# A change to a kernel

A Trainium2 kernel in raw Bass. Each change is traced through the code before it is run; then its result is given, and at the end why.

## The inputs

The reference program's inputs, by name, type and shape:

~~~text
x: float32 [8, 56, 56, 256]
L0_conv_qkv_w: float32 [768, 256]
L0_conv_qkv_b: float32 [768]
L0_conv_lepe_w: float32 [256, 1, 3, 3]
L0_conv_lepe_b: float32 [256]
L0_conv_out_w: float32 [256, 256]
L0_conv_out_b: float32 [256]
L1_conv_wg: float32 [3, 3, 256]
L1_conv_wg1: float32 [3, 3, 256]
L1_conv_g_gamma: float32 [256]
L1_conv_g_beta: float32 [256]
L1_conv_g_mean: float32 [256]
L1_conv_g_var: float32 [256]
L1_conv_g1_gamma: float32 [256]
L1_conv_g1_beta: float32 [256]
L1_conv_g1_mean: float32 [256]
L1_conv_g1_var: float32 [256]
L1_conv_out_gamma: float32 [256]
L1_conv_out_beta: float32 [256]
L1_conv_out_mean: float32 [256]
L1_conv_out_var: float32 [256]
L2_conv_w_qkv: float32 [256, 768]
L2_conv_b_qkv: float32 [768]
L2_conv_w_g1: float32 [256, 64]
L2_conv_b_g1: float32 [64]
L2_conv_w_g2: float32 [64, 2]
L2_conv_b_g2: float32 [2]
L2_conv_dw_kernel: float32 [3, 3, 1, 256]
L2_conv_dw_bias: float32 [256]
L2_conv_w_proj: float32 [256, 256]
L2_conv_b_proj: float32 [256]
L3_conv_w: float32 [3, 3, 256, 256]
~~~

## The kernel

This version passes the check below. Parts that the changes do not touch are left out, as marked.

~~~python
from contextlib import ExitStack
import numpy as np
import concourse.bass as bass
from concourse import mybir
ALU = mybir.AluOpType
ACT = mybir.ActivationFunctionType
AX = mybir.AxisListType
F32 = mybir.dt.float32
# ... lines 9 to 14 stand in the diff
N = H * W
PW = W + 2
PN = (H + 2) * PW
TAPS = 9
# ... lines 19 to 21 left out
R0, S0 = 7, 8
REG0, TOK0 = R0 * R0, S0 * S0
TOPK = 4
HD = 32
# ... lines 26 to 31 stand in the diff
REG2, TOK2 = R2 * R2, S2 * S2
KEYS2 = TOPK * TOK2
HK2 = 2 * TOK2
SCALE2 = float(C // 8) ** -0.5
# ... lines 36 to 44 left out
    def __init__(self, sem, per, credit=0):
        self.sem, self.per, self.credit = sem, per, credit
    def at(self, img, k):
        return self.sem, img * self.per + (k + self.credit)
def build_blocks(nc, x, w0_qkv, b0_qkv, w0_lepe, b0_lepe, w0_out, b0_out,
# ... lines 50 to 53 left out
    with ExitStack() as ctx:
        stages = []
        def sb(name, shape, dt=F32):
            return ctx.enter_context(nc.sbuf_tensor(name, shape, dt))
        def dram(name, shape, dt=F32):
            return nc.dram_tensor(name, shape, dt, kind="Internal").ap()
        def stage(name, per, credit=0):
            stages.append(Stage(ctx.enter_context(nc.semaphore(name)), per, credit))
            return stages[-1]
        q_dram = dram("q_dram", [P, REG0, 2, TOK0])
        k_dram = dram("k_dram", [P, REG0, 2, TOK0])
        v_dram = dram("v_dram", [REG0, TOK0, C])
        q2_dram = dram("q2_dram", [P, REG2, 2, TOK2])
        k2_dram = dram("k2_dram", [P, REG2, 2, TOK2])
        v2_dram = dram("v2_dram", [REG2, TOK2, C])
# ... lines 69 to 71 left out
        bank = ctx.enter_context(nc.psum_tensor("bank", [P, 8, 512], F32))
# ... lines 73 to 75 left out
        att = sb("att", [P, 2, N])
# ... lines 77 to 80 left out
        diag = sb("diag", [P, TAPS, 2, P])
# ... lines 82 to 104 left out
        ident = mat[:, 0, :]
        lepe_b, out0_b = small[:, 0:2], small[:, 2:4]
        dw2_b, proj_b = small[:, 4:6], small[:, 6:8]
        top = [0]
        def carve(n, **shape):
            assert top[0] + n <= SC, (top[0], n)
            v = scratch[:, top[0]:top[0] + n]
            top[0] += n
            return v
# ... lines 114 to 121 left out
        pool_a = [pool_flat[:, 0:2 * H * R].rearrange("p (q y w) -> p q y w", q=2, y=H) for R in (R0, R2)]
        pool_m = [mean_flat[:, 0:2 * R * R].rearrange("p (q r) -> p q r", q=2) for R in (R0, R2)]
        qkr = [qkr_flat[:, 0:4 * R * R].rearrange("p (k a r) -> p k a r", k=2, a=2) for R in (R0, R2)]
        aff = carve(REG2)
        v8 = carve(8)
        i8 = carve(8).bitcast(U32)
        idx_row = carve(REG2 * TOPK).bitcast(U32)
# ... lines 129 to 135 stand in the diff
        ee = carve(TILES * KEYS0).rearrange("p (j n) -> p j n", j=TILES)
        er = carve(TILES * KEYS0).rearrange("p (j n) -> p j n", j=TILES)
        pt = carve(2 * 2 * P).rearrange("p (s c n) -> p s c n", s=2, c=2)
        best = carve(2 * TILES * KEPT).rearrange("p (s j n) -> p s j n", s=2, j=TILES)
        ebest = carve(TILES * KEPT).rearrange("p (j n) -> p j n", j=TILES)
        nmax = carve(2 * TILES).rearrange("p (s j) -> p s j", s=2)
        zsum = carve(2 * TILES).rearrange("p (s j) -> p s j", s=2)
        rz = carve(2 * TILES).rearrange("p (s j) -> p s j", s=2)
        osb = carve(TILES * HD).rearrange("p (j d) -> p j d", j=TILES)
# ... lines 145 to 151 left out
        gwt = carve(TOPK)
        gws = carve((REG2 // 2) * TOPK).rearrange("p (u t) -> p u t", t=TOPK)
# ... lines 154 to 160 stand in the diff
        w2p = carve(2 * KEYS2).rearrange("p (s n) -> p s n", s=2)
        pt2 = carve(2 * 2 * P).rearrange("p (s c n) -> p s c n", s=2, c=2)
        max2, z2, rz2 = carve(2), carve(2), carve(2)
        assert top[0] <= base_attn - REG2 * TOPK
        vp16 = vpad[:, 0:2 * PN].bitcast(BF16)
        parts = [v.rearrange("p (q y x) -> p q y x", q=2, y=H + 2) for v in
                 (vp16[:, 0:2 * PN], vp16[:, 2 * PN:4 * PN], att[:, :, :].rearrange("p a n -> p (a n)")[:, 0:PN].bitcast(BF16))]
# ... lines 168 to 176 left out
        def v2_view(a, shift):
            o = a * V2A + VOFF2 + shift
            return vpad[:, o:o + REG2 * VW2].rearrange("p (w y x) -> p w y x", y=8, x=8)
        VP0 = vpad[:, 0:2 * PN].rearrange("p (a y x) -> p a y x", a=2, y=H + 2)
        passed = ctx.enter_context(nc.semaphore("passed"))
# ... lines 182 to 217 left out
        NR = (R0, R2)
# ... lines 219 to 221 left out
        v_padded = [stage(f"v_padded{l}", NR[l], 1) for l in range(2)]
# ... lines 223 to 225 left out
        v_out = [stage(f"v_out{l}", 16 * NR[l], 1) for l in range(2)]
# ... lines 227 to 229 left out
        aff_mm = [stage(f"aff_mm{l}", 1) for l in range(2)]
        idx_found = [stage(f"idx_found{l}", 1) for l in range(2)]
# ... lines 232 to 238 stand in the diff
        topk_step = ctx.enter_context(nc.semaphore("topk_step"))
        topped = stage("topped", NT)
# ... lines 241 to 243 left out
        pt_evac = stage("pt_evac", NT, 4)
        pv_done = stage("pv_done", REG0)
        o_norm = stage("o_norm", REG0)
        o_turned = stage("o_turned", REG0, 1)
        o_evac = stage("o_evac", REG0, 2)
# ... lines 249 to 258 left out
        gw_out = stage("gw_out", 16)
        gw_in = stage("gw_in", 32)
# ... lines 261 to 268 stand in the diff
        weighted2 = stage("weighted2", NP2, 2)
        turned2 = stage("turned2", NP2, 2)
        pt2_evac = stage("pt2_evac", NP2, 2)
        pv2_done = stage("pv2_done", NP2)
        out2_evac = stage("out2_evac", NP2, 2)
        w3_half = stage("w3_half", 0)
        w3_made = stage("w3_made", 0)
        part_made = [stage(f"part_made{k}", 2) for k in range(3)]
        rest_made = stage("rest_made", 2)
# ... lines 278 to 285 stand in the diff
        y_turned = stage("y_turned", 2 * CHUNKS)
# ... lines 287 to 289 left out
        w0raw = wraw[:, 0:6 * C].rearrange("p (m c) -> p m c", m=6)
        o0raw = wraw[:, 6 * C:8 * C].rearrange("p (m c) -> p m c", m=2)
        BLK = (S0 * S0 * R0, S2 * S2 * R2)
        SS, RR = (S0, S2), (R0, R2)
        def region_view(img3, l, row):
            s = SS[l]
            return img3[:, bass.ds(row * s, s), :].rearrange("p y (w x) -> p w y x", x=s)
# ... lines 297 to 299 left out
        def sp_project(sp, img, l):
            R, T = RR[l], (TOK0, TOK2)[l]
            qd, kd, vd = ((q_dram, k_dram, v_dram), (q2_dram, k2_dram, v2_dram))[l]
            with sp.Fori(0, R) as i:
                sp.wait_ge(*qk_evac_a[l].at(img, 3 * i + 3))
                sp.sem_inc(passed, 1)
                sp.wait_ge(*qkv_evac_v[l].at(img, 3 * i + 1))
                sp.dma_start(qd[:, bass.ds(i * R, R)], qks[l][:, 0]).then_inc(qk_out[l].sem, 16)
                sp.dma_start(kd[:, bass.ds(i * R, R)], qks[l][:, 1]).then_inc(qk_out[l].sem, 16)
                sp.wait_ge(*vtk_evac[l].at(img, 4 * i + 4))
                sp.dma_start(vd[bass.ds(i * R, R)].rearrange("w t c -> t w c"), vtk[0:T, 0:R]).then_inc(v_out[l].sem, 16)
            idd = (idx0_dram, idx2_dram)[l]
            sp.wait_ge(*idx_found[l].at(img, 1))
            sp.dma_start(idd[:, :], i8[0:R * R, 0:TOPK]).then_inc(idx_out[l].sem, 16)
            sp.wait_ge(*idx_out[l].at(img, 16))
            sp.dma_start(idx_row[0:1, 0:R * R * TOPK], idd.rearrange("(o r) t -> o (r t)", o=1)).then_inc(idx_in[l].sem, 16)
# ... lines 316 to 340 stand in the diff
            sp.wait_ge(*gw_out.at(img, 16))
            for i in range(2):
                sp.dma_start(gws[64 * i:64 * i + 64], gw_dram.rearrange("(o w i) t -> i o w t", i=2, o=1)[i].to_broadcast([64, NP2, TOPK])).then_inc(gw_in.sem, 16)
# ... lines 344 to 368 stand in the diff
                sp.wait_ge(*y_evac.at(img, 2 * g + 2))
                sp.dma_start(out[img, 8 * g:8 * g + 8].rearrange("(k y) x c -> (y x) k c", k=4), tok[0:TOK, s]).then_inc(y_out[s].sem, 16)
            sp.wait_ge(*y_out[0].at(img, 64))
            sp.sem_inc(passed, 1)
            sp.wait_ge(*y_out[1].at(img, 48))
            sp.sem_inc(passed, 1)
# ... lines 375 to 381 left out
        def pe_project(pe, img, l):
# ... lines 383 to 394 left out
            if l == 1:
# ... lines 396 to 399 left out
                pe.sem_inc(passed, 1)
# ... lines 401 to 403 left out
                pe.sem_inc(passed, 1)
            pe.wait_ge(*idx_found[l].at(img, 1))
            pe.sem_inc(passed, 1)
            with pe.Fori(0, R) as i:
# ... lines 408 to 419 left out
                for u in range(4):
                    pe.wait_ge(*vtk_evac[l].at(img, 4 * i + u - 1))
                    pe.sem_inc(passed, 1)
                    for w in range(2 * u, min(2 * u + 2, R)):
                        for a in range(2):
                            t = pe.transpose(bank[0:T, 6 + u % 2, (w % 2) * C + a * P:(w % 2) * C + (a + 1) * P],
                                             vrow[:, a, w * T:(w + 1) * T], ident)
# ... lines 427 to 435 stand in the diff
                pe.wait_ge(*kept.at(img, r * TILES + j + 1))
                pe.wait_ge(*pt_evac.at(img, r * TILES + j - 1))
# ... lines 438 to 500 stand in the diff
                        lhs = o0t[:, a, q, :] if l == 0 else p2s[:, a, q::2]
                        m = pe.matmul(bank[:, 2 + q, 0:n], lhsT=lhs, rhs=att[:, a, bass.ds(i * n, n)], start=a == 0, stop=a == 1)
                    m.then_inc(om_mm[l].sem, 1)
        def pe_layer1(pe, img):
            def conv(i, which, q):
                d, done = ((diag, g_mm), (diag_g1, g1_mm))[which]
# ... lines 507 to 532 left out
            pe.wait_ge(*diag_made[2].at(img, 1))
            for n in range(4):
                piece(0, n)
            with pe.Fori(0, CH1 - 1) as i:
                chunk(i, True)
# ... lines 538 to 572 stand in the diff
            pe.sem_inc(passed, 1)
            def chunk(g, b):
                pe.wait_ge(*c3_added.at(img, 2 * g - 2))
                n = 0
                for k in (2, 1, 0):
                    for t in range(TAPS):
# ... lines 579 to 600 left out
        def act_gn(act, img, n):
# ... lines 602 to 604 left out
            act.activation(xnp[:, 1, 1:H + 1, 1:W + 1], res[:, 1, :].rearrange("p (y x) -> p y x", x=W), ACT.Identity,
                           bias=gm[:, 4:5], scale=gm[:, 3:4]).then_inc(xn_a.sem, 1)
        def act_project(act, img, l):
            R, T, n = RR[l], (TOK0, TOK2)[l], BLK[l]
            bias = (bias0, bias2)[l]
            if l == 1:
                act_gate(act, img)
            with act.Fori(0, R) as i:
                for m in range(3):
# ... lines 614 to 617 left out
                    act.activation(qks[l][:, kind, :, a, :], bank[:, m, 0:n].rearrange("p (w t) -> p w t", w=R), ACT.Identity,
                                   bias=bias[:, kind, a:a + 1]).then_inc(qk_evac_a[l].sem, 1)
                for u in range(4):
                    act.wait_ge(*v_turned[l].at(img, 4 * i + u + 1))
                    if u == 0:
                        act.wait_ge(*v_out[l].at(img, 16 * i))
                    w1 = min(2 * u + 2, R)
                    act.activation(vtk[0:T, 2 * u:w1], bank[0:T, 6 + u % 2, 0:(w1 - 2 * u) * C].rearrange("p (w c) -> p w c", c=C),
                                   ACT.Copy).then_inc(vtk_evac[l].sem, 1)
        def act_gate(act, img):
            act.wait_ge(*hid_mm.at(img, 1))
            act.activation(hid[0:REG2, :], bank[0:REG2, 5, 0:REG2], ACT.Relu, bias=wg2s[:, 2:3]).then_inc(hid_relu.sem, 1)
# ... lines 630 to 634 left out
            act.activation(gauss[0:REG2, :], gauss[0:REG2, :], ACT.Exp, scale=-0.5, accum_out=gsum[0:REG2, 0:1]).then_inc(gauss_exp.sem, 1)
        def act_attend2(act, img):
            def exp(u, s):
                act.wait_ge(*logit2.at(img, u + 1))
                act.wait_ge(*weighted2.at(img, u - 1))
                act.activation(e2[:, s], lg2[:, s], ACT.Exp, bias=max2[:, s:s + 1], scale=SCALE2, accum_out=z2[:, s:s + 1]).then_inc(exped2.sem, 1)
            def pair(u, s, last=False):
                if not last:
                    exp(u + 1, 1 - s)
# ... lines 644 to 650 stand in the diff
            exp(0, 0)
            with act.Fori(0, NP2 // 2 - 1) as n:
                pair(2 * n, 0)
                pair(2 * n + 1, 1)
            pair(NP2 - 2, 0)
            pair(NP2 - 1, 1, last=True)
        def act_layer3(act, img):
            for q in range(2):
                act.activation(parts[0][:, q], xnp[:, q], ACT.Copy).then_inc(part_made[0].sem, 1)
            for q in range(2):
                act.wait_ge(*rest_made.at(img, q + 1))
# ... lines 662 to 669 stand in the diff
                act.activation(ebest[:, j], best[:, s, j, :], ACT.Exp, bias=nmax[:, s, j:j + 1], accum_out=zsum[:, s, j:j + 1])
                act.activation(er[:, j, :], rem[:, j, :], ACT.Exp, bias=nmax[:, s, j:j + 1])
                act.activation(ee[:, j, :], sc_sb[:, s, j, :], ACT.Exp, bias=nmax[:, s, j:j + 1]).then_inc(exped.sem, 1)
            def evac(r, j):
                act.wait_ge(*p_turned.at(img, r * TILES + j + 1))
# ... lines 675 to 695 stand in the diff
                region(2 * i + 1, 1)
# ... lines 697 to 702 stand in the diff
            b = (out0_b, proj_b)[l]
            with act.Fori(0, R) as i:
                for q in range(2):
                    act.wait_ge(*om_mm[l].at(img, 2 * i + q + 1))
                    act.wait_ge(*om_added[l].at(img, 2 * i + q - 1))
                    act.activation(otmp[:, 0, q, 0:n], bank[:, 2 + q, 0:n], ACT.Identity, bias=b[:, q:q + 1]).then_inc(om_evac[l].sem, 1)
        def act_layer1(act, img):
            for q in range(2):
                m = act.activation(VP0[:, q, 1:H + 1, 1:W + 1], res[:, q, :].rearrange("p (y x) -> p y x", x=W), ACT.Identity,
                                   bias=gm[:, 4:5], scale=gm[:, 3:4])
            m.then_inc(mirror_in.sem, 1)
            def evac_conv(i, which):
                mm, out_, done = ((g_mm, ax1, ax_evac), (g1_mm, ay1, ay_evac))[which]
                for q in range(2):
                    act.wait_ge(*mm.at(img, 2 * i + q + 1))
                    act.activation(out_[:, q].rearrange("p (h n) -> p h n", h=2), bank[:, 2 * q:2 * q + 2, 0:E1 // 2], ACT.Relu,
                                   bias=bnc[:, which, q, 1:2], scale=bnc[:, which, q, 0:1]).then_inc(done.sem, 1)
            def chunk(i, ahead):
                act.wait_ge(*y1_added.at(img, i))
                evac_conv(i, 1)
                for n, (src, dst) in enumerate(((hA, cpx), (hB, cpy))):
                    act.wait_ge(*sobel_done.at(img, 2 * i + n + 1))
                    act.activation(dst, src, ACT.Square, scale=0.5).then_inc(squared.sem, 1)
# ... lines 726 to 728 left out
                act.activation(hB.rearrange("p q (y x) -> p q y x", x=W), rows, ACT.Copy).then_inc(h_set.sem, 1)
# ... lines 730 to 739 left out
        def act_store(act, img):
            for g in range(CHUNKS):
                for k2 in range(2):
# ... lines 743 to 745 left out
                    act.activation(tok[0:TOK, g % 2, 2 * k2:2 * k2 + 2].rearrange("p k (c q) -> p k q c", q=2),
                                   bank[0:TOK, 4 + (2 * g + k2) % 4, :].rearrange("p (k q c) -> p k q c", k=2, q=2), ACT.Copy).then_inc(y_evac.sem, 1)
        def dve_gn(dve, img, n, eps):
# ... lines 749 to 776 left out
            dve.tensor_scalar(xnp[:, 0, 1:H + 1, 1:W + 1], res[:, 0, :].rearrange("p (y x) -> p y x", x=W),
                              gm[:, 3:4], gm[:, 4:5], ALU.mult, ALU.add).then_inc(xn_v.sem, 1)
            dve.wait_ge(*xn_v.at(img, n + 1))
            dve.wait_ge(*xn_a.at(img, n + 1))
            dve.sem_inc(passed, 1)
        def dve_diag(dve, k, w, dst=None):
# ... lines 783 to 786 left out
            dve.drain().then_inc(diag_made[k].sem, 1)
        def dve_project(dve, img, l):
# ... lines 789 to 799 left out
            bias = (bias0, bias2)[l]
# ... lines 801 to 865 left out
        def dve_attend2(dve, img):
# ... lines 867 to 883 left out
            dve.wait_ge(*v_padded[1].at(img, R2))
            dve.wait_ge(*qk_out[1].at(img, 32 * R2))
            dve.wait_ge(*v_out[1].at(img, 16 * R2))
# ... lines 887 to 896 left out
        def dve_layer3(dve, img):
# ... lines 898 to 905 left out
            def chunk(g, b):
                dve.wait_ge(*c3_mm.at(img, g + 1))
                for o in range(2):
                    r = res[:, o, bass.ds(g * CHUNK, CHUNK)]
                    dve.tensor_tensor(r, r, bank[:, b + o, 0:CHUNK], ALU.add).then_inc(c3_added.sem, 1)
# ... lines 911 to 915 left out
        def dve_attend0(dve, img):
            def pair(r, s, h):
                j0 = 2 * h
                dve.wait_ge(*s_copied.at(img, r * TILES + j0 + 2))
                dve.wait_ge(*exped.at(img, (r - 1) * TILES + j0 + 2))
                dve.sem_inc(passed, 1)
                n = 0
                for k in range(4):
                    for j in (j0, j0 + 1):
                        src = sc_sb[:, s, j] if k == 0 else rem[:, j]
                        if k > 0:
                            dve.wait_ge(topk_step, n - 1)
                        dve.max(best[:, s, j, 8 * k:8 * k + 8], src).then_inc(topk_step, 1)
                        n += 1
                    for j in (j0, j0 + 1):
                        src = sc_sb[:, s, j] if k == 0 else rem[:, j]
                        dve.wait_ge(topk_step, n - 1)
                        ins = dve.match_replace(rem[:, j], best[:, s, j, 8 * k:8 * k + 8], src, REMOVED)
                        ins.then_inc(topk_step, 1)
                        n += 1
                dve.tensor_scalar(nmax[:, s, j0:j0 + 2], best[:, s, j0:j0 + 2, 0], -1.0, None, ALU.mult).then_inc(topped.sem, 2)
                dve.wait_ge(topk_step, n)
                dve.sem_clear(topk_step)
            def norm(r, s):
                dve.wait_ge(*exped.at(img, (r + 1) * TILES))
                dve.reciprocal(rz[:, s], zsum[:, s])
                dve.drain()
                dve.wait_ge(*pv_done.at(img, r + 1))
                dve.wait_ge(*o_turned.at(img, r))
                dve.tensor_tensor(osb[:, :, :], bank[:, 6 + s, 0:P].rearrange("p (j d) -> p j d", j=TILES),
# ... lines 946 to 954 stand in the diff
            region(0, 0, first=True)
            with dve.Fori(0, 24) as i:
# ... lines 957 to 976 stand in the diff
        def dve_bn(dve):
            dve.tensor_scalar(bns[:, :, 3:12:4], bns[:, :, 3:12:4], BN_EPS, None, ALU.add)
# ... lines 979 to 1085 left out
        def pool_project(pool, img, l):
            R, n = RR[l], BLK[l]
            with pool.Fori(0, R) as i:
                pool.wait_ge(*qkv_evac_v[l].at(img, 3 * i + 3))
                for a in range(2):
                    if l == 0:
                        dst = region_view(VP0[:, a, 1:H + 1, 1:W + 1], 0, i)
                        src = vrow[:, a, 0:n].rearrange("p (w y x) -> p w y x", w=R, y=S0)
                    else:
                        dst = v2_view(a, 0)[:, bass.ds(i * R2, R2), 0:S2, 0:S2]
                        src = vrow[:, a, 0:n].rearrange("p (w y x) -> p w y x", w=R, y=S2)
# ... lines 1097 to 1125 left out
        def pool_output(pool, img, l):
            R, n, s = RR[l], BLK[l], SS[l]
            with pool.Fori(0, R) as i:
                for q in range(2):
                    pool.wait_ge(*om_evac[l].at(img, 2 * i + q + 1))
                    v = region_view(res[:, q, :].rearrange("p (y x) -> p y x", x=W), l, i)
                    pool.tensor_tensor(v, v, otmp[:, 0, q, 0:n].rearrange("p (w y x) -> p w y x", w=R, y=s), ALU.add).then_inc(om_added[l].sem, 1)
            pool.drain().then_inc(res_done.sem, 1)
        @block.sync
        def _(sp):
            def const(dst, src):
                sp.dma_start(dst, src).then_inc(const_in.sem, 16)
# ... lines 1138 to 1162 left out
            sp.dma_start(w3raw.rearrange("p (t q f) -> p t q f", t=TAPS, q=2), w3.rearrange("y x (p q) f -> p (y x) q f", q=2)).then_inc(const_in.sem, 16)
            with nc.allow_non_contiguous_dma("parameters of single channels"):
# ... lines 1165 to 1169 left out
                for w, src in ((g_w, w1_g), (g1_w, w1_g1)):
                    for q in range(2):
                        sp.dma_start(w[:, q, :], src.rearrange("y x (p q) -> q p (y x)", q=2)[q]).then_inc(const_in.sem, 16)
                for q in range(2):
                    sp.dma_start(bns[:, q, :], bn1.rearrange("n (p q) -> q p n", q=2)[q]).then_inc(const_in.sem, 16)
            with sp.Fori(0, B) as img:
# ... lines 1176 to 1184 left out
                if LAYERS > 2:
                    sp.sem_inc(passed, 1)
# ... lines 1187 to 1190 left out
        def _(pe):
# ... lines 1192 to 1201 left out
            with pe.Fori(0, B) as img:
# ... lines 1203 to 1210 left out
                            t = pe.transpose(bank[:, b, k * TOK:(k + 1) * TOK], tok[0:TOK, g % 2, k, q::2], mat[0:TOK, 0, 0:TOK])
                        t.then_inc(x_turned.sem, 1)
# ... lines 1213 to 1219 stand in the diff
                    pe_layer1(pe, img)
                if LAYERS > 2:
# ... lines 1222 to 1228 stand in the diff
                    pe_layer3(pe, img)
                pe_store(pe, img)
        @block.scalar
        def _(act):
# ... lines 1233 to 1237 left out
            with act.Fori(0, B) as img:
                for g in range(CHUNKS):
                    act.wait_ge(*x_turned.at(img, 2 * g + 1))
                    act.activation(res[:, 0, g * CHUNK:(g + 1) * CHUNK], bank[:, (2 * g) % 8, 0:CHUNK], ACT.Copy).then_inc(x_evac_a.sem, 1)
# ... lines 1242 to 1260 left out
        def _(dve):
# ... lines 1262 to 1280 left out
            with dve.Fori(0, B) as img:
# ... lines 1282 to 1285 left out
                dve.wait_ge(*x_evac_a.at(img, CHUNKS))
                dve_gn(dve, img, 0, 1e-5)
# ... lines 1288 to 1294 stand in the diff
                    dve.wait_ge(*res_done.at(img, 1))
                    dve_gn(dve, img, 1, 1e-5)
                    dve.wait_ge(*mirrored.at(img, 1))
                    dve.sem_inc(passed, 1)
                    dve_layer1(dve, img)
                if LAYERS > 2:
                    dve_gn(dve, img, 2, 1e-5)
# ... lines 1302 to 1308 stand in the diff
                    dve_layer3(dve, img)
        @block.gpsimd
        def _(pool):
            for st in CREDITS:
                pool.sem_inc(st.sem, st.credit)
            with pool.Fori(0, B) as img:
                pool.wait_ge(*res_done.at(img, 0))
                pool.sem_inc(passed, 1)
# ... lines 1317 to 1323 left out
                if LAYERS > 2:
                    pool.wait_ge(*res_done.at(img, 2))
                    pool.sem_inc(passed, 1)
# ... lines 1327 to 1332 stand in the diff
        "L1_conv_wg", "L1_conv_wg1", "L2_conv_w_qkv", "L2_conv_b_qkv", "L2_conv_w_g1", "L2_conv_b_g1", "L2_conv_w_g2",
# ... lines 1334 to 1362 left out
~~~

## The check

Each version is built for the chip and then run in the instruction-level simulator with its race detector on. The run must end, and the outputs must be finite and agree with the reference within bounds. A version can fail by a data race, a semaphore race, a deadlock, NaN or inf, wrong values, a read of memory that it has not written, or a refusal by the build. The simulator fills memory that was never written with NaN and refuses most reads of bytes that still belong to an earlier tile. The race detector takes semaphore waits and drains, with what follows from them, as order. Queue order serves between TensorE's matmuls and transposes, except in the row-tile case below; on another engine it does not order a compute instruction's write after an earlier compute instruction's read, whatever the distance. It also counts as data races, when nothing orders them, two engines on one PSUM bank and 32-partition quadrant, reads included; two matmuls from different row tiles of one tiling mode into one bank and quadrant; and two Pool instructions in which different Q7 cores both read or both write the same 16 partitions, the cores being counted from each operand's start partition. A wait on an engine's compute instruction covers its earlier compute instructions. Most reads of SBUF or PSUM bytes last written under another tensor's name are refused, padding included.

## Change 1, to the kernel above

~~~diff
--- before.py
+++ after.py
@@ -9,6 +9,7 @@
 BF16 = mybir.dt.bfloat16
 F16 = mybir.dt.float16
 U32 = mybir.dt.uint32
+SP, POOL = mybir.EngineType.SP, mybir.EngineType.Pool
 P = 128
 H = W = 56
 C = 256
@@ -26,6 +27,7 @@
 TILES = 4
 KEYS0 = TOPK * TOK0
 KEPT = KEYS0 // 8
+VS = 4
 REMOVED = -1.0e30
 SCALE0 = float(C) ** -0.5
 R2, S2 = 8, 7
@@ -129,7 +131,7 @@
         base_attn = top[0]
         qg = carve(2 * 2 * TOK0).rearrange("p (s a t) -> p s a t", s=2, a=2)
         kg = carve(2 * TOPK * 2 * TOK0).rearrange("p (s t a n) -> p s t a n", s=2, t=TOPK, a=2)
-        vg = carve(2 * 2 * C).rearrange("p (s c n) -> p s c n", s=2, c=2)
+        vg = carve(VS * 2 * C).rearrange("p (s c n) -> p s c n", s=VS, c=2)
         sc_sb = carve(2 * TILES * KEYS0).rearrange("p (s j n) -> p s j n", s=2, j=TILES)
         top[0] = 0
         rem = carve(TILES * KEYS0).rearrange("p (j n) -> p j n", j=TILES)
@@ -154,7 +156,7 @@
         q2g_flat = carve(2 * 2 * 2 * 64)
         q2g = q2g_flat.rearrange("p (s i a t) -> p s i a t", s=2, i=2, a=2)
         k2g = carve(2 * 2 * TOPK * 2 * TOK2).rearrange("p (s i t a n) -> p s i t a n", s=2, i=2, t=TOPK, a=2)
-        v2g = carve(2 * 2 * 2 * C).rearrange("p (s i c n) -> p s i c n", s=2, i=2, c=2)
+        v2g = carve(VS * 2 * 2 * C).rearrange("p (s i c n) -> p s i c n", s=VS, i=2, c=2)
         top[0] = 0
         lg2 = carve(2 * KEYS2).rearrange("p (s n) -> p s n", s=2)
         e2 = carve(2 * KEYS2).rearrange("p (s n) -> p s n", s=2)
@@ -232,7 +234,7 @@
         idx_out = [stage(f"idx_out{l}", 16) for l in range(2)]
         idx_in = [stage(f"idx_in{l}", 16) for l in range(2)]
         kq_in = [stage(f"kq_in{s}", 16 * 5 * (25 - s)) for s in range(2)]
-        v_in = [stage(f"v_in{s}", 16 * 4 * (25 - s)) for s in range(2)]
+        v_in = [stage(f"v_in{s}", 16 * 4 * len(range(s, REG0, VS))) for s in range(VS)]
         NT = REG0 * TILES
         scored = stage("scored", NT)
         s_copied = stage("s_copied", NT, 4)
@@ -261,8 +263,8 @@
         q2_zeroed = stage("q2_zeroed", 1)
         vp_zeroed = stage("vp_zeroed", 1)
         NP2 = REG2 // 2
-        kq2_in = [stage(f"kq2_in{s}", 16 * 10 * NP2 // 2) for s in range(2)]
-        v2_in = [stage(f"v2_in{s}", 16 * 8 * NP2 // 2) for s in range(2)]
+        kq2_in = [stage(f"kq2_in{s}", 16 * 9 * NP2 // 2) for s in range(2)]
+        v2_in = [stage(f"v2_in{s}", 16 * 8 * NP2 // VS) for s in range(VS)]
         scored2 = stage("scored2", NP2)
         logit2 = stage("logit2", NP2, 2)
         exped2 = stage("exped2", NP2, 2)
@@ -278,8 +280,6 @@
         c3_mm = stage("c3_mm", CHUNKS)
         c3_added = stage("c3_added", 2 * CHUNKS, 3)
         diag_made = [stage(f"diag_made{k}", 1) for k in range(4)]
-        dw_mm = [stage(f"dw_mm{l}", 2 * NR[l]) for l in range(2)]
-        dw_evac = [stage(f"dw_evac{l}", 2 * NR[l], 4) for l in range(2)]
         om_mm = [stage(f"om_mm{l}", 2 * NR[l]) for l in range(2)]
         om_evac = [stage(f"om_evac{l}", 2 * NR[l], 4) for l in range(2)]
         om_added = [stage(f"om_added{l}", 2 * NR[l], 4) for l in range(2)]
@@ -316,25 +316,27 @@
             sp.wait_ge(*idx_in[l].at(img, 16))
             sp.wait_ge(*qk_out[l].at(img, 32 * R))
             sp.wait_ge(*v_out[l].at(img, 16 * R))
+        def numbers(engine, at, n, limit):
+            return nc.values_load_multi_w_load_instructions(idx_row[0:1, bass.ds(at, n)], engines=(engine,), min_val=0, max_val=limit - 1)[1]
         def sp_gather0(sp, img):
-            def gather(r, s, i, wait):
-                ids = [sp.value_load(idx_row[0:1, bass.ds(r * TOPK + t, 1)], min_val=0, max_val=REG0 - 1) for t in range(TOPK)]
+            def gather(r, s, v, wait, wait_v):
+                ids = numbers(SP, r * TOPK, TOPK, REG0)
                 if wait:
                     sp.wait_ge(*scored.at(img, (r - 1) * TILES))
                 sp.dma_start(qg[:, s], q_dram[:, bass.ds(r, 1)].rearrange("p r a t -> p (r a) t")).then_inc(kq_in[s].sem, 16)
                 for t in range(TOPK):
                     sp.dma_start(kg[:, s, t], k_dram[:, bass.ds(ids[t], 1)].rearrange("p r a t -> p (r a) t")).then_inc(kq_in[s].sem, 16)
-                if wait:
-                    sp.wait_ge(*pv_done.at(img, r - 1))
+                if wait_v:
+                    sp.wait_ge(*pv_done.at(img, r - VS + 1))
                 for t in range(TOPK):
-                    sp.dma_start(vg[64 * (t % 2):64 * (t % 2) + 64, s, t // 2], v_dram[bass.ds(ids[t], 1)].rearrange("r t c -> (r t) c")).then_inc(v_in[s].sem, 16)
+                    sp.dma_start(vg[64 * (t % 2):64 * (t % 2) + 64, v, t // 2], v_dram[bass.ds(ids[t], 1)].rearrange("r t c -> (r t) c")).then_inc(v_in[v].sem, 16)
             sp.sem_inc(passed, 1)
-            gather(0, 0, 0, False)
-            gather(1, 1, 0, False)
-            with sp.Fori(0, 23) as i:
-                gather(2 * i + 2, 0, i, True)
-                gather(2 * i + 3, 1, i, True)
-            gather(48, 0, 24, True)
+            for r in range(VS):
+                gather(r, r % 2, r, r >= 2, False)
+            with sp.Fori(1, REG0 // VS) as i:
+                for v in range(VS):
+                    gather(VS * i + v, v % 2, v, True, True)
+            gather(REG0 - 1, 0, 0, True, True)
         def sp_gather2(sp, img):
             sp.wait_ge(*gwt_done.at(img, 1))
             sp.dma_start(gw_dram, gwt[0:REG2, :]).then_inc(gw_out.sem, 16)
@@ -344,25 +346,35 @@
             sp.wait_ge(*q2_zeroed.at(img, 1))
             def gather(u, s, wait):
                 sp.sem_inc(passed, 1)
-                ids = [[sp.value_load(idx_row[0:1, bass.ds((2 * u + i) * TOPK + t, 1)], min_val=0, max_val=REG2 - 1) for t in range(TOPK)]
-                       for i in range(2)]
+                ids = numbers(SP, 2 * u * TOPK, 2 * TOPK, REG2)
                 if wait:
                     sp.wait_ge(*scored2.at(img, u - 1))
-                for i in range(2):
-                    sp.dma_start(q2g[:, s, i, :, 0:TOK2], q2_dram[:, bass.ds(2 * u + i, 1)].rearrange("p r a t -> p (r a) t")).then_inc(kq2_in[s].sem, 16)
-                    for t in range(TOPK):
-                        sp.dma_start(k2g[:, s, i, t], k2_dram[:, bass.ds(ids[i][t], 1)].rearrange("p r a t -> p (r a) t")).then_inc(kq2_in[s].sem, 16)
-                if wait:
-                    sp.wait_ge(*pv2_done.at(img, u - 1))
+                sp.dma_start(q2g[:, s, :, :, 0:TOK2].rearrange("p i a t -> p (i a) t"), q2_dram[:, bass.ds(2 * u, 2)].rearrange("p r a t -> p (r a) t")).then_inc(kq2_in[s].sem, 16)
                 for i in range(2):
                     for t in range(TOPK):
-                        sp.dma_start(v2g[TOK2 * (t % 2):TOK2 * (t % 2) + TOK2, s, i, t // 2],
-                                     v2_dram[bass.ds(ids[i][t], 1)].rearrange("r t c -> (r t) c")).then_inc(v2_in[s].sem, 16)
+                        sp.dma_start(k2g[:, s, i, t], k2_dram[:, bass.ds(ids[i * TOPK + t], 1)].rearrange("p r a t -> p (r a) t")).then_inc(kq2_in[s].sem, 16)
             gather(0, 0, False)
             gather(1, 1, False)
             with sp.Fori(1, NP2 // 2) as n:
                 gather(2 * n, 0, True)
                 gather(2 * n + 1, 1, True)
+        def pool_gather2(pool, img):
+            def gather(u, s, wait):
+                ids = numbers(POOL, 2 * u * TOPK, 2 * TOPK, REG2)
+                if wait:
+                    pool.wait_ge(*pv2_done.at(img, u - VS + 1))
+                for i in range(2):
+                    for t in range(TOPK):
+                        pool.dma_start(v2g[TOK2 * (t % 2):TOK2 * (t % 2) + TOK2, s, i, t // 2],
+                                     v2_dram[bass.ds(ids[i * TOPK + t], 1)].rearrange("r t c -> (r t) c")).then_inc(v2_in[s].sem, 16)
+            pool.wait_ge(*v_out[1].at(img, 16 * R2))
+            pool.wait_ge(*idx_in[1].at(img, 16))
+            pool.sem_inc(passed, 1)
+            for v in range(VS):
+                gather(v, v, False)
+            with pool.Fori(1, NP2 // VS) as n:
+                for v in range(VS):
+                    gather(VS * n + v, v, True)
         def sp_store(sp, img):
             for g in range(CHUNKS):
                 s = g % 2
@@ -427,9 +439,10 @@
                     t.then_inc(v_turned[l].sem, 1)
         def pe_attend0(pe, img):
             def score(r, s, j):
-                pe.wait_ge(*s_copied.at(img, r * TILES + j - 3))
-                for a in range(2):
-                    m = pe.matmul(bank[64 * a:64 * a + 64, j, 0:KEYS0], lhsT=qg[32 * j:32 * j + 32, s, a, :],
+                if j % 2 == 0:
+                    pe.wait_ge(*s_copied.at(img, r * TILES + j - 2))
+                for a in range(2):
+                    m = pe.matmul(bank[64 * a:64 * a + 64, j // 2, (j % 2) * KEYS0:(j % 2 + 1) * KEYS0], lhsT=qg[32 * j:32 * j + 32, s, a, :],
                                   rhs=kg[32 * j:32 * j + 32, s, :, a, :], start=True, stop=True)
                 m.then_inc(scored.sem, 1)
             def turn(r, j):
@@ -438,63 +451,63 @@
                 for c in range(2):
                     t = pe.transpose(bank[:, 4 + j % 2, c * P:(c + 1) * P], ee[:, j, c * P:(c + 1) * P], ident)
                 t.then_inc(p_turned.sem, 1)
-            def values(r, s, j):
+            def values(r, s, v, j):
                 pe.wait_ge(*pt_evac.at(img, r * TILES + j + 1))
-                if j == 0:
-                    pe.wait_ge(*o_evac.at(img, r - 1))
                 for a in range(2):
                     for c in range(2):
                         m = pe.matmul(bank[64 * a:64 * a + 64, 6 + s, j * HD:(j + 1) * HD],
                                       lhsT=pt[:, j % 2, c, a * 64:a * 64 + 64],
-                                      rhs=vg[:, s, c, a * P + 32 * j:a * P + 32 * j + HD], start=c == 0, stop=c == 1)
+                                      rhs=vg[:, v, c, a * P + 32 * j:a * P + 32 * j + HD], start=c == 0, stop=c == 1)
                 if j == TILES - 1:
                     m.then_inc(pv_done.sem, 1)
+            def depthwise(r, s):
+                pe.wait_ge(*o_evac.at(img, r - 1))
+                y, x = r // R0, r % R0
+                for a in range(2):
+                    for t in range(TAPS):
+                        pe.matmul(bank[:, 2 + s, a * TOK0:(a + 1) * TOK0], lhsT=diag[:, t, a, :],
+                                  rhs=VP0[:, a, bass.ds(y * S0 + t // 3, S0), bass.ds(x * S0 + t % 3, S0)],
+                                  start=a == 0 and t == 0, stop=False)
             def turn_out(r, s):
                 pe.wait_ge(*o_norm.at(img, r + 1))
-                pe.transpose(bank[:, 6 + s, 2 * P:3 * P], osb[:, :, :].rearrange("p j d -> p (j d)"), ident).then_inc(o_turned.sem, 1)
-            def region(r, s, nth_next, nth, first=False, last=False):
+                pe.matmul(bank[:, 2 + s, 0:P], lhsT=osb[:, :, :].rearrange("p j d -> p (j d)"), rhs=ident, start=False, stop=True).then_inc(o_turned.sem, 1)
+            def region(r, v, nth_next, nth, first=False, last=False):
+                s = v % 2
                 if not last:
                     pe.wait_ge(*kq_in[1 - s].at(img, 80 * nth_next))
+                    for j in range(TILES):
+                        score(r + 1, 1 - s, j)
+                depthwise(r, s)
                 for j in range(TILES):
-                    if not last:
-                        score(r + 1, 1 - s, j)
                     turn(r, j)
-                    if j == 0:
-                        pe.wait_ge(*v_in[s].at(img, 64 * nth))
-                    if j == 2 and not first:
-                        turn_out(r - 1, 1 - s)
                     if j > 0:
-                        values(r, s, j - 1)
-                values(r, s, TILES - 1)
+                        if j == 1:
+                            pe.wait_ge(*v_in[v].at(img, 64 * nth))
+                        values(r, s, v, j - 1)
+                    elif not first:
+                        values(r - 1, 1 - s, (v - 1) % VS, TILES - 1)
+                if not first:
+                    turn_out(r - 1, 1 - s)
+            pe.wait_ge(*diag_made[0].at(img, 1))
+            pe.wait_ge(*v_padded[0].at(img, R0))
             pe.wait_ge(*kq_in[0].at(img, 80))
             for j in range(TILES):
                 score(0, 0, j)
             region(0, 0, 1, 1, first=True)
-            with pe.Fori(0, 23) as i:
-                region(2 * i + 1, 1, i + 2, i + 1)
-                region(2 * i + 2, 0, i + 2, i + 2)
-            region(47, 1, 25, 24)
-            region(48, 0, None, 25, last=True)
-            turn_out(48, 0)
-        def pe_depthwise(pe, img, l):
+            with pe.Fori(0, REG0 // VS - 1) as i:
+                region(4 * i + 1, 1, 2 * i + 2, i + 1)
+                region(4 * i + 2, 2, 2 * i + 2, i + 1)
+                region(4 * i + 3, 3, 2 * i + 3, i + 1)
+                region(4 * i + 4, 0, 2 * i + 3, i + 2)
+            for r in range(REG0 - VS, REG0):
+                region(r, r % VS, (r + 1) // 2 + 1, r // VS + 1, last=r == REG0 - 1)
+            values(REG0 - 1, 0, 0, TILES - 1)
+            turn_out(REG0 - 1, 0)
+        def pe_output(pe, img, l):
             R, n = RR[l], BLK[l]
-            pe.wait_ge(*diag_made[0 if l == 0 else 3].at(img, 1))
-            pe.wait_ge(*v_padded[l].at(img, R))
+            pe.wait_ge(*(o_evac.at(img, REG0) if l == 0 else out2_evac.at(img, NP2)))
             pe.sem_inc(passed, 1)
             with pe.Fori(0, R) as i:
-                for a in range(2):
-                    pe.wait_ge(*dw_evac[l].at(img, 2 * i + a - 1))
-                    for t in range(TAPS):
-                        if l == 0:
-                            src = region_view(VP0[:, a, t // 3:t // 3 + H, t % 3:t % 3 + W], 0, i)
-                        else:
-                            src = v2_view(a, (t // 3 - 1) * 8 + t % 3 - 1)[:, bass.ds(i * R2, R2), 0:S2, 0:S2]
-                        m = pe.matmul(bank[:, a, 0:n], lhsT=diag[:, t, a, :], rhs=src, start=t == 0, stop=t == TAPS - 1)
-                    m.then_inc(dw_mm[l].sem, 1)
-        def pe_output(pe, img, l):
-            R, n = RR[l], BLK[l]
-            with pe.Fori(0, R) as i:
-                pe.wait_ge(*dw_evac[l].at(img, 2 * i + 2))
                 for q in range(2):
                     pe.wait_ge(*om_evac[l].at(img, 2 * i + q - 1))
                     for a in range(2):
@@ -538,35 +551,45 @@
             chunk(CH1 - 1, False)
         def pe_attend2(pe, img):
             def score(u, s, nth):
-                pe.wait_ge(*kq2_in[s].at(img, 160 * nth))
+                pe.wait_ge(*kq2_in[s].at(img, 144 * nth))
                 pe.wait_ge(*logit2.at(img, u - 1))
                 for i in range(2):
                     for a in range(2):
                         m = pe.matmul(bank[64 * i:64 * i + 64, s, 0:KEYS2], lhsT=q2g[:, s, i, a, :], rhs=k2g[:, s, i, :, a, :], start=a == 0, stop=a == 1)
                 m.then_inc(scored2.sem, 1)
-            def pair(u, s, nth, ahead):
+            def pair(u, v, ahead, nth_v):
+                s = v % 2
                 if ahead is not None:
                     score(u + 1, 1 - s, ahead)
+                pe.wait_ge(*out2_evac.at(img, u - 1))
+                for a in range(2):
+                    for t in range(TAPS):
+                        pe.matmul(bank[:, 4 + s, 2 * a * TOK2:2 * (a + 1) * TOK2], lhsT=diag[:, t, a, :],
+                                  rhs=v2_view(a, (t // 3 - 1) * 8 + t % 3 - 1)[:, bass.ds(2 * u, 2), 0:S2, 0:S2], start=a == 0 and t == 0, stop=False)
                 pe.wait_ge(*weighted2.at(img, u + 1))
                 pe.wait_ge(*pt2_evac.at(img, u - 1))
                 for c in range(2):
                     t = pe.transpose(bank[0:HK2, 2 + s, c * P:(c + 1) * P], w2p[:, s, c * HK2:(c + 1) * HK2], ident)
                 t.then_inc(turned2.sem, 1)
-                pe.wait_ge(*v2_in[s].at(img, 128 * nth))
+                pe.wait_ge(*v2_in[v].at(img, 128 * nth_v))
                 pe.wait_ge(*pt2_evac.at(img, u + 1))
-                pe.wait_ge(*out2_evac.at(img, u - 1))
+                pe.sem_inc(passed, 1)
                 for a in range(2):
                     for i in range(2):
                         for c in range(2):
-                            m = pe.matmul(bank[:, 4 + s, (2 * a + i) * TOK2:(2 * a + i + 1) * TOK2], lhsT=v2g[0:HK2, s, i, c, a * P:(a + 1) * P],
-                                          rhs=pt2[0:HK2, s, c, 64 * i:64 * i + TOK2], start=c == 0, stop=c == 1)
+                            m = pe.matmul(bank[:, 4 + s, (2 * a + i) * TOK2:(2 * a + i + 1) * TOK2], lhsT=v2g[0:HK2, v, i, c, a * P:(a + 1) * P],
+                                          rhs=pt2[0:HK2, s, c, 64 * i:64 * i + TOK2], start=False, stop=(a, i, c) == (1, 1, 1))
                 m.then_inc(pv2_done.sem, 1)
+            pe.wait_ge(*diag_made[3].at(img, 1))
+            pe.wait_ge(*v_padded[1].at(img, R2))
+            pe.sem_inc(passed, 1)
             score(0, 0, 1)
-            with pe.Fori(0, NP2 // 2 - 1) as n:
-                pair(2 * n, 0, n + 1, n + 1)
-                pair(2 * n + 1, 1, n + 1, n + 2)
-            pair(NP2 - 2, 0, NP2 // 2, NP2 // 2)
-            pair(NP2 - 1, 1, NP2 // 2, None)
+            with pe.Fori(0, NP2 // VS - 1) as n:
+                for v in range(VS):
+                    pair(VS * n + v, v, 2 * n + (v + 1) // 2 + 1, n + 1)
+            for v in range(VS):
+                u = NP2 - VS + v
+                pair(u, v, (u + 1) // 2 + 1 if v < VS - 1 else None, NP2 // VS)
         def pe_layer3(pe, img):
             for k in range(3):
                 pe.wait_ge(*part_made[k].at(img, 2))
@@ -644,7 +667,10 @@
                 act.wait_ge(*turned2.at(img, u + 1))
                 act.activation(pt2[0:HK2, s], bank[0:HK2, 2 + s, 0:2 * P].rearrange("p (c n) -> p c n", c=2), ACT.Copy).then_inc(pt2_evac.sem, 1)
                 act.wait_ge(*pv2_done.at(img, u + 1))
-                act.activation(att[:, :, bass.ds(u * HK2, HK2)], bank[:, 4 + s, 0:4 * TOK2].rearrange("p (a n) -> p a n", a=2), ACT.Copy).then_inc(out2_evac.sem, 1)
+                for a in range(2):
+                    m = act.activation(att[:, a, bass.ds(u * HK2, HK2)], bank[:, 4 + s, 2 * a * TOK2:2 * (a + 1) * TOK2], ACT.Identity,
+                                       bias=dw2_b[:, a:a + 1])
+                m.then_inc(out2_evac.sem, 1)
             act.wait_ge(*v_padded[1].at(img, R2))
             act.wait_ge(*qk_out[1].at(img, 32 * R2))
             act.wait_ge(*v_out[1].at(img, 16 * R2))
@@ -662,8 +688,8 @@
                 act.activation(parts[1][:, q], xnp[:, q], ACT.Copy).then_inc(part_made[1].sem, 1)
         def act_attend0(act, img):
             def copy(r, s, j):
-                act.wait_ge(*scored.at(img, r * TILES + j + 1))
-                act.activation(sc_sb[:, s, j, :], bank[:, j, 0:KEYS0], ACT.Copy, scale=SCALE0).then_inc(s_copied.sem, 1)
+                act.wait_ge(*scored.at(img, r * TILES + j + 2))
+                act.activation(sc_sb[:, s, j:j + 2, :], bank[:, j // 2, :].rearrange("p (j n) -> p j n", j=2), ACT.Copy, scale=SCALE0).then_inc(s_copied.sem, 2)
             def exps(r, s, j):
                 act.wait_ge(*topped.at(img, r * TILES + j + 1))
                 act.wait_ge(*p_turned.at(img, r * TILES + j - 3))
@@ -675,21 +701,25 @@
                 act.activation(pt[:, j % 2], bank[:, 4 + j % 2, 0:2 * P].rearrange("p (c n) -> p c n", c=2), ACT.Copy).then_inc(pt_evac.sem, 1)
             def out_evac(r, s):
                 act.wait_ge(*o_turned.at(img, r + 1))
-                act.activation(att[:, :, bass.ds(r * TOK0, TOK0)], bank[:, 6 + s, 2 * P:3 * P].rearrange("p (a t) -> p a t", a=2), ACT.Copy).then_inc(o_evac.sem, 1)
+                for a in range(2):
+                    m = act.activation(att[:, a, bass.ds(r * TOK0, TOK0)], bank[:, 2 + s, a * TOK0:(a + 1) * TOK0], ACT.Identity,
+                                       bias=lepe_b[:, a:a + 1])
+                m.then_inc(o_evac.sem, 1)
             def region(r, s, first=False, last=False):
                 for j in range(TILES):
-                    if not last:
+                    if not last and j % 2 == 0:
                         copy(r + 1, 1 - s, j)
                     exps(r, s, j)
                     if j > 0:
                         evac(r, j - 1)
-                    if j == 3 and not first:
-                        out_evac(r - 1, 1 - s)
-                evac(r, TILES - 1)
+                    elif not first:
+                        evac(r - 1, TILES - 1)
+                if not first:
+                    out_evac(r - 1, 1 - s)
             act.wait_ge(*v_padded[0].at(img, R0))
             act.wait_ge(*qk_out[0].at(img, 32 * R0))
             act.wait_ge(*v_out[0].at(img, 16 * R0))
-            for j in range(TILES):
+            for j in (0, 2):
                 copy(0, 0, j)
             region(0, 0, first=True)
             with act.Fori(0, 23) as i:
@@ -697,6 +727,7 @@
                 region(2 * i + 2, 0)
             region(47, 1)
             region(48, 0, last=True)
+            evac(48, TILES - 1)
             out_evac(48, 0)
         def act_output(act, img, l):
             R, n = RR[l], BLK[l]
@@ -946,9 +977,9 @@
                                   rz[:, s].unsqueeze(2).to_broadcast([P, TILES, HD]), ALU.mult).then_inc(o_norm.sem, 1)
             def region(r, s, first=False):
                 pair(r, s, 0)
+                pair(r, s, 1)
                 if not first:
                     norm(r - 1, 1 - s)
-                pair(r, s, 1)
             dve.wait_ge(*v_padded[0].at(img, R0))
             dve.wait_ge(*qk_out[0].at(img, 32 * R0))
             dve.wait_ge(*v_out[0].at(img, 16 * R0))
@@ -957,20 +988,6 @@
                 region(2 * i + 1, 1)
                 region(2 * i + 2, 0)
             norm(48, 0)
-        def dve_depthwise(dve, img, l):
-            R, n = RR[l], BLK[l]
-            b = (lepe_b, dw2_b)[l]
-            if l == 0:
-                dve.wait_ge(*o_evac.at(img, REG0))
-                dve.sem_inc(passed, 1)
-            else:
-                dve.wait_ge(*out2_evac.at(img, NP2))
-                dve.sem_inc(passed, 1)
-            with dve.Fori(0, R) as i:
-                for a in range(2):
-                    dve.wait_ge(*dw_mm[l].at(img, 2 * i + a + 1))
-                    dve.scalar_tensor_tensor(att[:, a, bass.ds(i * n, n)], bank[:, a, 0:n], b[:, a:a + 1], att[:, a, bass.ds(i * n, n)],
-                                             ALU.add, ALU.add).then_inc(dw_evac[l].sem, 1)
         def tt(eng, out_, a, b, op):
             eng.tensor_tensor(out_, a, b, op)
             eng.drain()
@@ -1213,7 +1230,6 @@
                 pe_gn(pe, img, 0)
                 pe_project(pe, img, 0)
                 pe_attend0(pe, img)
-                pe_depthwise(pe, img, 0)
                 pe_output(pe, img, 0)
                 if LAYERS > 1:
                     pe_gn(pe, img, 1)
@@ -1222,7 +1238,6 @@
                     pe_gn(pe, img, 2)
                     pe_project(pe, img, 1)
                     pe_attend2(pe, img)
-                    pe_depthwise(pe, img, 1)
                     pe_output(pe, img, 1)
                 if LAYERS > 3:
                     pe_gn(pe, img, 3)
@@ -1288,7 +1303,6 @@
                 dve_diag(dve, 0, lepe_w)
                 dve_project(dve, img, 0)
                 dve_attend0(dve, img)
-                dve_depthwise(dve, img, 0)
                 if LAYERS > 1:
                     dve_diag(dve, 1, g_w)
                     dve_diag(dve, 2, g1_w, diag_g1)
@@ -1302,7 +1316,6 @@
                     dve_diag(dve, 3, dw2_w)
                     dve_project(dve, img, 1)
                     dve_attend2(dve, img)
-                    dve_depthwise(dve, img, 1)
                 if LAYERS > 3:
                     dve.wait_ge(*res_done.at(img, 3))
                     dve_gn(dve, img, 3, 1e-5)
@@ -1327,6 +1340,7 @@
                     pool.memset(vpad[:, :], 0.0)
                     pool.drain()
                     pool_project(pool, img, 1)
+                    pool_gather2(pool, img)
                     pool_output(pool, img, 1)
 _BN1 = [f"L1_conv_{n}_{k}" for n in ("g", "g1", "out") for k in ("gamma", "beta", "mean", "var")]
 _INS = ["x", "L0_conv_qkv_w", "L0_conv_qkv_b", "L0_conv_lepe_w", "L0_conv_lepe_b", "L0_conv_out_w", "L0_conv_out_b",
~~~

### Trace

1. The diff, hunk by hunk.
- Constants: `SP`, `POOL`, `VS = 4`.
- Scratch: `vg` goes from 2 to 4 slots (1024 to 2048 words); `v2g` from 2 to 4 (2048 to 4096 words).
- Stages: `v_in` and `v2_in` per slot, `kq2_in` from 10 to 9 DMAs a pair, `dw_mm` and `dw_evac` removed.
- Gathers: `numbers` loads indices in one call; layer-2 V moves to `pool_gather2`.
- `pe_attend0`: scores go from bank `j` to bank `j // 2`, column half `j % 2`; depthwise goes to banks 2 and 3; `turn_out` becomes an accumulating matmul; `values` of tile 3 slides one region.
- `pe_attend2`: depthwise is accumulated in bank `4 + s`.
- ACT: copies of two tiles, biased evacuations. DVE: `norm` after both pairs, `dve_depthwise` removed. Call sites follow.

2. Semaphore totals. `v_in[s]` per image is 64 * len(range(s, 49, 4)): 13 regions for slot 0 and 12 for the others. The gather does r = 0..3, then i = 1..11 (r = 4..47), then r = 48 into slot 0: 13, 12, 12, 12. They agree. `kq2_in` is 1 + 8 = 9 DMAs, 144, matching `144 * nth`. `v2_in` is 8 pairs a slot, 128 each, matching `128 * nth_v`. PE trips in layer 0: i = 0 waits `kq_in[0]` 160 in region 1 for region 2, its second use of slot 0. The tail region 47 waits (48)//2+1 = 25 uses for region 48. These agree.

3. Can a four-slot V buffer be overwritten early? Gather r = 4 waits `pv_done.at(img, 1)`, that is region 0's values, the last reader of slot 0. r = 48 waits 45, covering region 44. For layer 2, u = 4 waits `pv2_done` 1. Covered. No cycle shows either: region 1's PE work needs only the first three gathers, which need `scored` from region 0 at most.

4. Depthwise accumulation. `start=a == 0 and t == 0` clears bank `2 + s` over all four quadrants, since M = 128. The a = 1 tap 0 finds clear bits in columns 64:128 and overwrites; the remaining taps add. `turn_out` uses `start=False` over columns 0:128, all bits set, so it adds osb.T. The Trainium skill states that rule for bits per quadrant and column. Reuse waits for `o_evac.at(img, r - 1)`, which with credit 2 demands r - 1 real evacuations, so region r - 2, the bank's last user, is out.

5. The removed wait of `values` on `o_evac` at j = 0 now stands in `depthwise`, earlier in the same PE region. Region r - 2's evacuation follows its `o_turned`, which follows `o_norm`, so DVE's read of bank `6 + s` is finished before `values(r, s, v, 0)`.

6. `pt` slots after the slide. PE order is turn(r,0), values(r-1,3), turn(r,1), values(r,0). ACT's `evac(r, 1)` rewrites `pt[:,1]` after `p_turned` for (r,1), which covers values(r-1,3). `evac(r, 0)` rewrites slot 0 after turn(r,0), which follows values(r-1,2). Closed.

7. Scores. Old line: `bank[64 * a:64 * a + 64, j, 0:KEYS0]`, one bank per j. New line: `bank[64 * a:64 * a + 64, j // 2, (j % 2) * KEYS0:(j % 2 + 1) * KEYS0]`, with `lhsT=qg[32 * j:32 * j + 32, ...]`. KEYS0 = 256, so two tiles fill the 512 columns exactly. For region 0:
- j = 0: SBUF partitions 0:32, row tile 0; bank 0, columns 0:256, partitions 0:64 then 64:128.
- j = 1: partitions 32:64, row tile 32; bank 0, columns 256:512, the same partitions.
- j = 2 and j = 3: row tiles 64 and 96, both bank 1.

K = 32 and M = 64 for all, so the tiling mode is one and the same. Does anything order j = 1 after j = 0? The wait is now `if j % 2 == 0: pe.wait_ge(*s_copied.at(img, r * TILES + j - 2))`. For j = 1 none is executed, and the loop `for j in range(TILES): score(0, 0, j)` issues it straight after. The `then_inc(scored.sem, 1)` on j = 0 is not waited on by PE.

8. Could queue order or disjoint columns save it? The Trainium skill's PSUM page says different row tiles cannot access the same PSUM bank at the same time and that software must synchronise them. It measured the collision for writes into one bank and quadrant; separate columns are no separate RAM. The skill's TensorE page has matmuls of different row groups running concurrently, starting about 4 ns apart. The check states the same exception to queue order. So j = 0, a = 0 and j = 1, a = 0, both on bank 0, quadrants 0 and 1, are unordered, and likewise for a = 1. The pair recurs in every region, and in bank 1 for j = 2 and 3.

9. Does `start=True` of j = 1 also destroy tile 0? It clears bits only, and each score is one matmul, so data would survive. The fault is the collision, not the flags.

10. Remaining places. ACT's `copy` waits `scored` r * 4 + j + 2, so both halves of a bank are written, and its read covers 2 * 256 columns. PE's `s_copied` count for the next region at j = 0 is real 4r - 2, the first pair of the previous region: right. Layer 2: `out2_evac.at(img, u - 1)` precedes the new depthwise into bank `4 + s`; the biased evacuations read per a, 98 columns each, SBUF out. `pool_gather2` waits `v_out` and `idx_in` before reading. `q2g[..., 0:TOK2]` merges i and a with stride 64, legal.

11. Space: v2g grows by 8 KiB a partition against `SC`, whose line is left out, as are some carves between; the total cannot be formed.

12. Forecast. The unordered writes of score tiles 0 and 1 from different row tiles into bank 0 are met in the first region of image 0 on every schedule, before any layer-2 code. A space refusal is possible only on unseen lines. The expected first failure is a data race on PSUM.

Verdict before the run: it fails with a data race (chance of passing: 4 in 100).

### Result

The version failed with a data race.

~~~text
PsumBankConflict: PSUM bank conflict (core 0): PE WRITE(bank) and the earlier PE WRITE(bank) both use PSUM bank 0, partitions 0-31, and nothing orders them: the earlier instruction is PE instruction #266 and engine PE is only synchronized with PE instructions through #265. PSUM collision: two Tensor Engine matmuls from different row tiles (stationary operands at SBUF partitions 0 and 32, tiling mode 32x64) write the same PSUM bank quadrant (partitions 0-63 and 0-63) without ordering. The PE array runs different row tiles of one tiling mode concurrently; on trn2 this is NRT error 1004 (PSUM_COLLISION) at 4 or more fp32 columns per matmul and silently wrong sums at 1-2 columns.
Prior Instruction I-1958 :  PE Matmult wait:S[s_copied]>=R[PE_tmp_1955] out=[dt.float32@bank_set:[[4096, 64], [1, 256]]] in=[dt.float32@scratch_set+6608:[[13056, 32], [128, 4], [1, 64]], dt.float32@scratch_set+6352:[[13056, 32], [1, 64]]] start_tensor_calc=True stop_tensor_calc=True tile_size=(32, 64) tile_position=(0, 0) 
Current Instruction I-1960 :  PE Matmult out=[dt.float32@bank_set+256:[[4096, 64], [1, 256]]] in=[dt.float32@scratch_set+424400:[[13056, 32], [128, 4], [1, 64]], dt.float32@scratch_set+424144:[[13056, 32], [1, 64]]] start_tensor_calc=True stop_tensor_calc=True tile_size=(32, 64) tile_position=(32, 0) 
~~~

## Trying a fix

Steps 7 and 8 found this fault. The earlier instruction I-1958 is tile 0 at `tile_position=(0, 0)`, the current I-1960 tile 1 at `(32, 0)`, offset 256 in bank 0. PE is synchronized only through #265, not #266. Each odd tile needs a wait for its predecessor in `score`; all eight banks are taken.

~~~diff
--- before.py
+++ after.py
@@ -442,4 +442,6 @@
                 if j % 2 == 0:
                     pe.wait_ge(*s_copied.at(img, r * TILES + j - 2))
+                else:
+                    pe.wait_ge(*scored.at(img, r * TILES + j))
                 for a in range(2):
                     m = pe.matmul(bank[64 * a:64 * a + 64, j // 2, (j % 2) * KEYS0:(j % 2 + 1) * KEYS0], lhsT=qg[32 * j:32 * j + 32, s, a, :],
~~~

Before tile j = 1 or 3, the count r * 4 + j includes tile j - 1 of the same region, and its increment sits on the second matmul, so both halves are complete. PE waits only for its own earlier work, so no cycle arises and no total changes. The main risk is a fault that the early stop hid, likely in a buffer shared with left-out code, such as `diag_g1` after the removed `dve_depthwise` waits, or in the layer-2 gathers. Chance of passing: 72 in 100.

The patched version passed the check.

The run confirms that the added `scored` wait before each odd tile satisfies the check in both score banks and that no hidden fault stops the kernel; it was not run on a chip. The risk named for `diag_g1` was a guess at left-out lines, and no fault showed there. This cures the fault. It gives up the overlap of the two tiles of a bank, but keeps the packed scores and the paired copy. No printed place needs the same repair.

## Why change 1 failed

Different row tiles of one tiling mode may not write one PSUM bank and quadrant at once, and software must order them. The rule is in the message and on the Trainium skill's PSUM page. Disjoint columns do not help. Before the change each tile j had bank j to itself, so no two row tiles of a region shared a bank.

A chip would be harmed: 256 columns is far above the 4 at which the skill measured error 1004.

The trace in hindsight. The trace's forecast was right. Step 7 decided it by setting `32 * j` beside `j // 2` and finding no wait for odd j; step 8 added the rule and quadrants 0 and 1. The recount agrees: 13, 12, 12 and 12 gathers a slot, 160 for the second use of slot 0, 25 uses at region 47, 98 columns an evacuation, 8 KiB more for `v2g`. Step 11 rested on left-out lines; the first run settles that doubt, since the build accepted the kernel. That run stopped at the first pair in bank 0. The patched version went on through bank 1 and the a = 1 halves with the wait in place, and through both attention layers, and no second fault showed.

To carry over. When matmuls from different row tiles of one tiling mode are packed into one PSUM bank, check that a wait, direct or through another engine, or an explicit drain orders any two that share a quadrant; disjoint columns and TensorE queue order do not separate row tiles.
